# Ten-deep weight staging on one queue, a new split of the low-half rows between Vector and GpSimd, and per-tile gather semaphores

A Trainium2 kernel in raw Bass, reviewed for correctness before it was run.

## The reference

~~~python
import numpy as np
import jax
import jax.numpy as jnp
def _softmax(x, axis=-1):
    return jax.nn.softmax(x, axis=axis)
def _gelu(x):
    return jax.nn.gelu(x, approximate=True)
def _silu(x):
    return jax.nn.silu(x)
def _sigmoid(x):
    return jax.nn.sigmoid(x)
def _layernorm(x, axis=-1, eps=1e-05):
    m = jnp.mean(x, axis=axis, keepdims=True)
    v = jnp.var(x, axis=axis, keepdims=True)
    return (x - m) / jnp.sqrt(v + eps)
def _scatter_add(tgt, idx, src, axis=0):
    return tgt.at[idx].add(src)
def _segment_sum(src, seg, n):
    return jax.ops.segment_sum(src, seg, n)
kernel_name = 'mk_lm_tower_d1_tok_ids1024_r4_ae537c'
def setup_inputs(seed: int=0):
    np.random.seed(seed)
    _w = jnp.asarray
    def _rec_inputs():
        import jax
        import jax.numpy as jnp
        _rk = jax.random.key(seed)
        x = jax.random.randint(jax.random.fold_in(_rk, 1), (2, 2048), 0, 64, jnp.int32)
        return x
    x = _rec_inputs()
    def _L0_tok_setup():
        import jax, jax.numpy as jnp
        import numpy as np
        N_FFT = 64
        HOP = 64
        NUM_FREQ = N_FFT // 2 + 1
        def _stft_mag(sig, window):
            L = sig.shape[1]
            pad = N_FFT // 2
            x = jnp.pad(sig, ((0, 0), (pad, pad)), mode='reflect')
            n_frames = 1 + L // HOP
            idx = jnp.arange(n_frames)[:, None] * HOP + jnp.arange(N_FFT)[None, :]
            frames = x[:, idx] * window
            spec = jnp.fft.rfft(frames, axis=-1)
            r, im = (spec.real, spec.imag)
            m2 = r * r + im * im
            mag = jnp.where(m2 == 0, 0.0, jnp.sqrt(jnp.where(m2 == 0, 1.0, m2)))
            return (mag, n_frames)
        def _linear_interp_last(feat, out_len):
            in_len = feat.shape[-1]
            coord = jnp.clip((jnp.arange(out_len) + 0.5) * (in_len / out_len) - 0.5, 0.0, in_len - 1.0)
            i0 = jnp.floor(coord).astype(jnp.int32)
            i1 = jnp.minimum(i0 + 1, in_len - 1)
            w = (coord - i0).astype(feat.dtype)
            return feat[..., i0] * (1.0 - w) + feat[..., i1] * w
        key = jax.random.key(seed)
        k0, k1, k2 = jax.random.split(key, 3)
        B, L, V, d_model = (2, 256, 64, 256)
        d_emb = int(d_model * 0.7)
        d_stft = d_model - d_emb
        input_ids = jax.random.randint(k0, (B, L), 0, V)
        emb_table = jax.random.normal(k1, (V, d_emb), jnp.float32) * 0.02
        proj_w = jax.random.normal(k2, (d_stft, V * NUM_FREQ), jnp.float32) * 0.02
        proj_b = jnp.zeros((d_stft,), jnp.float32)
        n = jnp.arange(N_FFT, dtype=jnp.float32)
        window = 0.5 * (1.0 - jnp.cos(2.0 * jnp.pi * n / N_FFT))
        return {'input_ids': input_ids, 'emb_table': emb_table, 'proj_w': proj_w, 'proj_b': proj_b, 'window': window}
    _L0_tok_all = _L0_tok_setup()
    _L0_tok_in = {k: v for k, v in _L0_tok_all.items() if k in ('emb_table', 'proj_w', 'proj_b', 'window')}
    del _L0_tok_all
    def _L0_attn_setup():
        import jax, jax.numpy as jnp
        import numpy as np
        H = 256
        W_CTX = 2
        def _local_attention(x, Wq, bq, Wk, bk, Wv, bv):
            B, S, Hd = x.shape
            Q = x @ Wq + bq
            K = x @ Wk + bk
            V = x @ Wv + bv
            w = W_CTX
            win = 2 * w + 1
            idx = jnp.arange(S)[:, None] + jnp.arange(-w, w + 1)[None, :]
            valid = (idx >= 0) & (idx < S)
            idx_c = jnp.clip(idx, 0, S - 1)
            Kw = K[:, idx_c]
            Vw = V[:, idx_c]
            scores = jnp.einsum('bsh,bswh->bsw', Q, Kw) / jnp.sqrt(jnp.float32(Hd))
            scores = jnp.where(valid[None], scores, -jnp.inf)
            probs = jax.nn.softmax(scores, axis=-1)
            return jnp.einsum('bsw,bswh->bsh', probs, Vw)
        key = jax.random.key(seed)
        ks = jax.random.split(key, 7)
        B, S = (4, 512)
        sd = 1.0 / np.sqrt(H)
        inp = {'sequence_output': jax.random.normal(ks[0], (B, S, H), dtype=jnp.float32), 'Wq': jax.random.uniform(ks[1], (H, H), jnp.float32, -sd, sd), 'bq': jax.random.uniform(ks[2], (H,), jnp.float32, -sd, sd), 'Wk': jax.random.uniform(ks[3], (H, H), jnp.float32, -sd, sd), 'bk': jax.random.uniform(ks[4], (H,), jnp.float32, -sd, sd), 'Wv': jax.random.uniform(ks[5], (H, H), jnp.float32, -sd, sd), 'bv': jax.random.uniform(ks[6], (H,), jnp.float32, -sd, sd)}
        return inp
    _L0_attn_all = _L0_attn_setup()
    _L0_attn_in = {k: v for k, v in _L0_attn_all.items() if k in ('Wq', 'bq', 'Wk', 'bk', 'Wv', 'bv')}
    del _L0_attn_all
    def _L0_ffn_setup():
        import math
        import jax, jax.numpy as jnp
        import numpy as np
        E = 8
        K = 2
        CF = 1.25
        D = 256
        F = 512
        B, S = (4, 512)
        key = jax.random.key(seed)
        ks = jax.random.split(key, 8)
        sd = 1.0 / math.sqrt(D)
        sf = 1.0 / math.sqrt(F)
        return {'x': jax.random.normal(ks[0], (B, S, D), jnp.float32), 'router_w': jax.random.normal(ks[1], (D, E), jnp.float32) * sd, 'router_b': jnp.zeros((E,), jnp.float32), 'w1': jax.random.normal(ks[2], (E, D, F), jnp.float32) * sd, 'b1': jax.random.normal(ks[3], (E, F), jnp.float32) * 0.01, 'w2': jax.random.normal(ks[4], (E, F, D), jnp.float32) * sf, 'b2': jax.random.normal(ks[5], (E, D), jnp.float32) * 0.01}
    _L0_ffn_all = _L0_ffn_setup()
    _L0_ffn_in = {k: v for k, v in _L0_ffn_all.items() if k in ('router_w', 'router_b', 'w1', 'b1', 'w2', 'b2')}
    del _L0_ffn_all
    return {'x': x, 'L0_tok_emb_table': _L0_tok_in['emb_table'], 'L0_tok_proj_w': _L0_tok_in['proj_w'], 'L0_tok_proj_b': _L0_tok_in['proj_b'], 'L0_tok_window': _L0_tok_in['window'], 'L0_attn_Wq': _L0_attn_in['Wq'], 'L0_attn_bq': _L0_attn_in['bq'], 'L0_attn_Wk': _L0_attn_in['Wk'], 'L0_attn_bk': _L0_attn_in['bk'], 'L0_attn_Wv': _L0_attn_in['Wv'], 'L0_attn_bv': _L0_attn_in['bv'], 'L0_ffn_router_w': _L0_ffn_in['router_w'], 'L0_ffn_router_b': _L0_ffn_in['router_b'], 'L0_ffn_w1': _L0_ffn_in['w1'], 'L0_ffn_b1': _L0_ffn_in['b1'], 'L0_ffn_w2': _L0_ffn_in['w2'], 'L0_ffn_b2': _L0_ffn_in['b2']}
def reference(x, L0_tok_emb_table, L0_tok_proj_w, L0_tok_proj_b, L0_tok_window, L0_attn_Wq, L0_attn_bq, L0_attn_Wk, L0_attn_bk, L0_attn_Wv, L0_attn_bv, L0_ffn_router_w, L0_ffn_router_b, L0_ffn_w1, L0_ffn_b1, L0_ffn_w2, L0_ffn_b2):
    import jax
    import jax.numpy as jnp
    def _L0_tok_ref(input_ids, emb_table, proj_w, proj_b, window):
        import jax, jax.numpy as jnp
        import numpy as np
        N_FFT = 64
        HOP = 64
        NUM_FREQ = N_FFT // 2 + 1
        def _stft_mag(sig, window):
            L = sig.shape[1]
            pad = N_FFT // 2
            x = jnp.pad(sig, ((0, 0), (pad, pad)), mode='reflect')
            n_frames = 1 + L // HOP
            idx = jnp.arange(n_frames)[:, None] * HOP + jnp.arange(N_FFT)[None, :]
            frames = x[:, idx] * window
            spec = jnp.fft.rfft(frames, axis=-1)
            r, im = (spec.real, spec.imag)
            m2 = r * r + im * im
            mag = jnp.where(m2 == 0, 0.0, jnp.sqrt(jnp.where(m2 == 0, 1.0, m2)))
            return (mag, n_frames)
        def _linear_interp_last(feat, out_len):
            in_len = feat.shape[-1]
            coord = jnp.clip((jnp.arange(out_len) + 0.5) * (in_len / out_len) - 0.5, 0.0, in_len - 1.0)
            i0 = jnp.floor(coord).astype(jnp.int32)
            i1 = jnp.minimum(i0 + 1, in_len - 1)
            w = (coord - i0).astype(feat.dtype)
            return feat[..., i0] * (1.0 - w) + feat[..., i1] * w
        B, L = input_ids.shape
        V = emb_table.shape[0]
        word_embeds = emb_table[input_ids]
        sig = jax.nn.one_hot(input_ids, V, dtype=jnp.float32)
        sig = jnp.transpose(sig, (0, 2, 1)).reshape(B * V, L)
        mag, T = _stft_mag(sig, window)
        feat = mag.reshape(B, V, T, NUM_FREQ).transpose(0, 3, 1, 2)
        feat = feat.reshape(B, NUM_FREQ * V, T)
        up = _linear_interp_last(feat, L)
        stft_feat = jnp.transpose(up, (0, 2, 1))
        stft_enc = stft_feat @ proj_w.T + proj_b
        return jnp.concatenate([word_embeds, stft_enc], axis=-1)
    def _L0_attn_ref(sequence_output, Wq, bq, Wk, bk, Wv, bv):
        import jax, jax.numpy as jnp
        import numpy as np
        H = 256
        W_CTX = 2
        def _local_attention(x, Wq, bq, Wk, bk, Wv, bv):
            B, S, Hd = x.shape
            Q = x @ Wq + bq
            K = x @ Wk + bk
            V = x @ Wv + bv
            w = W_CTX
            win = 2 * w + 1
            idx = jnp.arange(S)[:, None] + jnp.arange(-w, w + 1)[None, :]
            valid = (idx >= 0) & (idx < S)
            idx_c = jnp.clip(idx, 0, S - 1)
            Kw = K[:, idx_c]
            Vw = V[:, idx_c]
            scores = jnp.einsum('bsh,bswh->bsw', Q, Kw) / jnp.sqrt(jnp.float32(Hd))
            scores = jnp.where(valid[None], scores, -jnp.inf)
            probs = jax.nn.softmax(scores, axis=-1)
            return jnp.einsum('bsw,bswh->bsh', probs, Vw)
        return _local_attention(sequence_output, Wq, bq, Wk, bk, Wv, bv)
    def _L0_ffn_ref(x, router_w, router_b, w1, b1, w2, b2):
        import math
        import jax, jax.numpy as jnp
        import numpy as np
        E = 8
        K = 2
        CF = 1.25
        D = 256
        F = 512
        B, S = (4, 512)
        b, s, d = x.shape
        xf = x.reshape(-1, d)
        T = b * s
        A = T * K
        cap = max(1, int(math.ceil(CF * A / E)))
        logits = xf @ router_w + router_b
        probs = jax.nn.softmax(logits, axis=-1)
        topk_p, topk_i = jax.lax.top_k(probs, K)
        topk_p = topk_p / jnp.clip(topk_p.sum(-1, keepdims=True), 1e-09)
        a_tok = jnp.repeat(jnp.arange(T), K)
        a_exp = topk_i.reshape(-1)
        a_w = topk_p.reshape(-1)
        order = jnp.argsort(a_exp)
        se, st, sw = (a_exp[order], a_tok[order], a_w[order])
        counts = jnp.bincount(se, length=E)
        starts = jnp.cumsum(counts) - counts
        rank = jnp.arange(A) - starts[se]
        keep = rank < cap
        slot = jnp.where(keep, se * cap + rank, E * cap)
        buf = jnp.zeros((E * cap + 1, d), x.dtype).at[slot].set(xf[st])
        buf = buf[:-1].reshape(E, cap, d)
        h = jax.nn.gelu(jnp.einsum('ecd,edf->ecf', buf, w1) + b1[:, None, :], approximate=False)
        eo = jnp.einsum('ecf,efd->ecd', h, w2) + b2[:, None, :]
        eo_flat = jnp.concatenate([eo.reshape(E * cap, d), jnp.zeros((1, d), x.dtype)], axis=0)
        w = jnp.where(keep, sw, 0.0)[:, None]
        out = jnp.zeros_like(xf).at[st].add(eo_flat[slot] * w)
        return out.reshape(b, s, d)
    h = _L0_tok_ref(x, L0_tok_emb_table, L0_tok_proj_w, L0_tok_proj_b, L0_tok_window)
    h = h + _L0_attn_ref(_layernorm(h, axis=-1), L0_attn_Wq, L0_attn_bq, L0_attn_Wk, L0_attn_bk, L0_attn_Wv, L0_attn_bv)
    h = h + _L0_ffn_ref(_layernorm(h, axis=-1), L0_ffn_router_w, L0_ffn_router_b, L0_ffn_w1, L0_ffn_b1, L0_ffn_w2, L0_ffn_b2)
    return h
_drawn_inputs = setup_inputs
def setup_inputs(seed=0):
    import zlib
    import numpy as np
    out = dict(_drawn_inputs(seed))
    spreads = {'L0_tok_proj_b': (0.0, 0.1), 'L0_ffn_router_b': (0.0, 0.1)}
    factors = {'L0_attn_Wq': 8.0,
     'L0_attn_bq': 38.272,
     'L0_attn_Wk': 8.0,
     'L0_attn_bk': 64.0,
     'L0_ffn_b1': 8.0,
     'L0_ffn_b2': 7.482}
    for name, (base, spread) in spreads.items():
        noise = np.random.default_rng([zlib.crc32(name.encode()), seed]).standard_normal(out[name].shape)
        drawn = base * np.exp(spread * noise) if base else spread * noise
        out[name] = jnp.asarray(drawn.astype(out[name].dtype))
    for name, factor in factors.items():
        out[name] = (out[name] * factor).astype(out[name].dtype)
    return out
~~~

## The kernel before

This version passed the check below.

Parts that the change does not touch are left out, as marked.

~~~python
from contextlib import ExitStack
import numpy as np
import concourse.bass as bass
from concourse import mybir
ALU = mybir.AluOpType
ACT = mybir.ActivationFunctionType
AX = mybir.AxisListType
F32 = mybir.dt.float32
F16 = mybir.dt.float16
BF16 = mybir.dt.bfloat16
I32 = mybir.dt.int32
P = 128
B, L = 2, 2048
TOK = B * L
V, NF, FR = 64, 33, 33
H, DE = 256, 179
DS = H - DE
NFP = 17
KZ = V + FR + 1
GRP, NG = 512, TOK // 512
NT = TOK // P
TPG = GRP // P
WCTX = 2
WIN = GRP + 2 * WCTX
KEYS = P + 2 * WCTX
HW = WIN // 2
OW = H + 8 + 1
E, FF = 8, 512
CAP = 1280
ST = CAP // P
HS = ST // 2
HALF = HS * P
CH = HALF // 2
NHALF = 2 * E
FT = FF // P
PAIRS0 = 10
PEEL = 3
TC = 8
XR = 4
EXTRA = 384
NV = 5
EPS = 1e-5
DFT_SCALE = 256.0
X_SCALE = 16.0
W_SCALE = 256.0
FRAMES_PER_BANK = 512 // (2 * NFP)
C_DFT = 0
C_IOTA = C_DFT + 4 * NFP
C_PART = C_IOTA + P
C_ID = C_PART + 1
C_TRI = C_ID + P
C_SUM = C_TRI + P
C_ROW97 = C_SUM + (NG // 2) ** 2
C_TILE = C_ROW97 + KZ
C_TOK = C_TILE + NT
C_RESET = C_TOK + NT
C_PREF = C_RESET + E * NT
NCONST = C_PREF + E
def wait(eng, sem, value):
    if isinstance(value, int) and value <= 0:
        return
    eng.wait_ge(sem, value)
def wait_apart(eng, sem, value):
# ... lines 64 to 66 left out
    if not isinstance(value, int):
        eng.nop(nofuse=True)
def at(ap, i):
    if isinstance(i, int):
        return ap[:, i]
    rest = " ".join("abc"[:len(ap.shape) - 2])
    return ap[:, bass.ds(i, 1)].rearrange(f"p o {rest} -> p (o {rest[0]}){rest[1:]}")
def build(nc, ids_frames, ids_win, window, emb, proj_w, proj_b, wq, wk, wv, bqk, bv, wr, br,
          w1, b1, w2, b2, consts, frames_of, masks, out):
    with ExitStack() as ctx:
        def sb(name, shape, dt=F32):
            return ctx.enter_context(nc.sbuf_tensor(name, shape, dt))
        def sem(name):
            return ctx.enter_context(nc.semaphore(name))
# ... lines 81 to 103 left out
        def carve(region, at, parts, dims, dt=F32, first=0):
            size = {F32: 4, I32: 4, F16: 2, BF16: 2}[dt]
            n = int(np.prod(dims))
            words = (n * size + 3) // 4
            ap = region[first:first + parts, at:at + words]
            if dt != F32:
                ap = ap.bitcast(dt)
            if len(dims) > 1:
                names = [f"d{i}" for i in range(len(dims))]
                ap = ap.rearrange(f"p ({' '.join(names)}) -> p {' '.join(names)}",
                                  **{m: d for m, d in zip(names[1:], dims[1:])})
            return ap
        onehot = carve(reg_h, 0, P, [B * FR, V], F16)
        sq = carve(reg_h, 2112, P, [B * FR, 2, NFP])
        sq_floor = carve(reg_h, 2112, P, [B * FR * NFP])
        m2 = carve(reg_h, 4356, P, [B * FR, NFP])
        root = carve(reg_h, 5478, P, [B * FR, NFP])
        mag = carve(reg_h, 6600, P, [NFP, B * FR])
        pw = carve(reg_a, 0, P, [NFP, DS])
        hc = reg_h[:, :].rearrange("p (t c) -> p t c", c=OW)
        hT = carve(reg_h, 0, P, [2, 2, FT, HALF], F16)
        y = carve(reg_h, 5120, P, [2, HS, H])
        gel = carve(reg_h, 7680, P, [2, CH])
        assert 7680 + 2 * CH <= NT * OW and 6600 + NFP * B * FR <= NT * OW
        zall = carve(reg_z, 0, KZ, [NG, WIN])
        ids = carve(reg_z, NG * WIN, V, [NG, WIN], I32)
        x2 = carve(reg_z, NG * WIN, P, [XR * TPG, 2 * H], F16)
        xg = carve(reg_z, 0, P, [2, HS, 2 * H], F16)
        xT = carve(reg_z, 2560, P, [2, 4, HALF], F16)
        stage = [carve(reg_h, 2 * FF * (n - 2), P, [2 * FF]) if 2 <= n < PAIRS0 else
                 carve(reg_w, 2 * FF * (n % 2), P, [2 * FF]) for n in range(2 * E)]
        oh_lo = carve(reg_w, 0, P, [P, NT], BF16)
        mask = carve(reg_a, 0, P, [4, TPG, KEYS])
        used = 4 * TPG * KEYS
        def work(parts, dims, dt=F32):
            nonlocal used
            ap = carve(reg_a, used, parts, dims, dt)
            used += (int(np.prod(dims)) * (2 if dt in (F16, BF16) else 4) + 3) // 4
            return ap
        u = work(KZ, [WIN])
        zq = work(KZ, [GRP])
# ... lines 145 to 189 left out
        win_s = sb("win_s", [P, 1])
        ids_f = carve(reg_h, 7722, P, [B * FR], I32)
        wd = carve(reg_h, 7788, P, [2, 2 * NFP])
        wd_hi = carve(reg_h, 7856, P, [2, 2 * NFP], F16)
        wd16 = carve(reg_h, 7890, P, [2, 2 * NFP], F16)
        bv_s = carve(reg_h, 8192, 1, [H])
        pbs = carve(reg_h, 8192, P, [DS])
        epsr = sb("epsr", [P, 1])
        r16 = sb("r16", [P, NT])
        hout = carve(reg_p, 0, P, [2, TPG, H])
        b2f = carve(reg_p, 0, 2, [E, H])
        bank = [ctx.enter_context(nc.psum_tensor(f"bank{i}", [P, 512], F32)) for i in range(8)]
        bank_s = [bank[0], bank[1]]
        x2_dram = nc.dram_tensor("x2_rows", [TOK, 2 * H], F16, kind="Internal").ap()
        inv_dram = nc.dram_tensor("inv_rows", [NG, WIN], F32, kind="Internal").ap()
        ld_con, ld_ids, ld_emb, ld_pw = sem("ld_con"), sem("ld_ids"), sem("ld_emb"), sem("ld_pw")
        ld_proj, ld_zc, ld_mask = sem("ld_proj"), sem("ld_zc"), sem("ld_mask")
        ld_win, ld_bias = sem("ld_win"), sem("ld_bias")
        ld_stage = [sem(f"ld_stage{k}") for k in range(PAIRS0)]
        ld_b2 = sem("ld_b2")
        wd_chain, wd_ready, oh_ready = sem("wd_chain"), sem("wd_ready"), sem("oh_ready")
        dft_done, sq_done, m2_done, root_done, mag_done = (sem(n) for n in (
            "dft_done", "sq_done", "m2_done", "root_done", "mag_done"))
        enc_done, t_zero, t_chain, ta_centred = sem("enc_done"), sem("t_zero"), sem("t_chain"), sem("ta_centred")
        tcT_done, tcT_ready = sem("tcT_done"), sem("tcT_ready")
        m_done, m_ready, q_done, k_done, qk_copied, qk_ready = (sem(n) for n in (
            "m_done", "m_ready", "q_done", "k_done", "qk_copied", "qk_ready"))
        v_done, v_chain, tb_centred, b_done, b_ready = (sem(n) for n in (
# ... lines 218 to 228 left out
        stats_ready, var_chain = sem("stats_ready"), sem("var_chain")
        hout_ready, scaled, pair_hi, stage_free = (sem(n) for n in (
            "hout_ready", "scaled", "pair_hi", "stage_free"))
        seed_ready, var_chain2, newton, x_hi, x_lo, low_chain, rows_sent = (sem(n) for n in (
            "seed_ready", "var_chain2", "newton", "x_hi", "x_lo", "low_chain", "rows_sent"))
        rt_chain, logits_ready, exps_ready, counts_ready, ranks_done, vals_ready = (sem(n) for n in (
            "rt_chain", "logits_ready", "exps_ready", "counts_ready", "ranks_done", "vals_ready"))
        eqs_ready, rhs_ready, tab_done, tab_copied, tab_chain, table_ready = (sem(n) for n in (
            "eqs_ready", "rhs_ready", "tab_done", "tab_copied", "tab_chain", "table_ready"))
        idx_ready, xt_done, xt_ready, l1_done, gelu_done, hi_ready, lo_ready = (sem(n) for n in (
            "idx_ready", "xt_done", "xt_ready", "l1_done", "gelu_done", "hi_ready", "lo_ready"))
        y_done, y_ready, b2_hi, b2_ready, misc_ready = (sem(n) for n in (
            "y_done", "y_ready", "b2_hi", "b2_ready", "misc_ready"))
        hout_sent = [sem(f"hout_sent{j}") for j in range(2)]
        gathered = [sem(f"gathered{j}") for j in range(2)]
        scattered = [sem(f"scattered{j}") for j in range(2)]
        gidx = sb("gidx", [P, 2, HS], I32)
        sidx = sb("sidx", [P, 2, HS], I32)
        iota_f = con[:, C_IOTA:C_IOTA + P]
        part_f = con[:, C_PART:C_PART + 1]
        ident = con[:, C_ID:C_ID + P]
        w1_v = w1.rearrange("e (k p) f -> p e k f", p=P)
        w2_v = w2.rearrange("e (k p) f -> p e k f", p=P)
        def load_stage(eng, n):
            src, k = ((w1_v, 2), (w2_v, FT))[n % 2]
            eng.dma_start(stage[n].rearrange("p (k c) -> p k c", k=k), src[:, n // 2, :, :]
                          ).then_inc(ld_stage[n if n < PAIRS0 else n % 2], 16)
        block = ctx.enter_context(nc.Block())
        chunks = [(c, min(FRAMES_PER_BANK, B * FR - c)) for c in range(0, B * FR, FRAMES_PER_BANK)]
        dft_bank = [bank[4], bank[5], bank[6], bank[7], bank[0]]
        @block.sync
        def _(sp):
            for half in range(2):
                sp.dma_start(ids_f[64 * half:64 * half + 64, :], ids_frames).then_inc(ld_ids, 16)
                sp.dma_start(win_s[64 * half:64 * half + 64, :], window).then_inc(ld_ids, 16)
            sp.dma_start(con[:, :], consts).then_inc(ld_con, 16)
            sp.dma_start(ids, ids_win.partition_broadcast(V)).then_inc(ld_win, 16)
# ... lines 266 to 268 left out
            for dst, src in ((wq_s, wq), (wk_s, wk), (wv_s, wv), (wr_s[:, :, :], wr)):
                sp.dma_start(dst, src.rearrange("(k p) n -> p k n", p=P)).then_inc(ld_proj, 16)
            sp.dma_start(bqk_s[:, :, :], bqk).then_inc(ld_proj, 16)
            sp.dma_start(bv_s, bv).then_inc(ld_proj, 16)
            sp.dma_start(br_s[:, :], br.partition_broadcast(P)).then_inc(ld_proj, 16)
            sp.dma_start(b1s[:, :, :], b1).then_inc(ld_bias, 16)
            load_stage(sp, 0)
            load_stage(sp, 1)
            sp.wait_ge(enc_done, 1)
            for n in range(2, PAIRS0):
                load_stage(sp, n)
            sp.dma_start(mask, masks).then_inc(ld_mask, 16)
            for n in (PAIRS0, PAIRS0 + 1):
                sp.wait_ge(stage_free, n - PAIRS0 + 1)
                load_stage(sp, n)
            sp.wait_ge(zm_used, NG)
            sp.dma_start(inv_std[KZ - 1:KZ, :, :], frames_of[FR:FR + 1, 0:2, :]).then_inc(one_landed, 16)
            def send_inverse(half):
                sp.wait_ge(rinv_ready, half + 1)
                sp.dma_start(inv_dram[half * (NG // 2):(half + 1) * (NG // 2), :],
                             rinv.rearrange("p h w -> p (h w)")).then_inc(rows_sent, 16)
                sp.wait_ge(rows_sent, 16 * (half + 1))
            def spread_inverse(g):
                wait(sp, u_ready, 2 * (g - 1))
                wait(sp, inv_landed, 16 * g)
                src = inv_dram[g:g + 1, :] if isinstance(g, int) else inv_dram[bass.ds(g, 1), :]
                dst = inv_std[0:KZ - 1, g % 2, :] if isinstance(g, int) else \
                    inv_std[0:KZ - 1, bass.ds(g % 2, 1), :].rearrange("p o w -> p (o w)")
                sp.dma_start(dst, src.partition_broadcast(KZ - 1)).then_inc(inv_landed, 16)
            def send_residual(i, j):
                g = 2 * i + j
                wait_apart(sp, hout_ready, (g + 1) * TPG)
                sp.dma_start(out[bass.ds(g * TPG, TPG), :, :].rearrange("t p c -> p t c"),
                             hout[:, j, :, :]).then_inc(hout_sent[j], 16)
            def send_rows(g):
                wait_apart(sp, x_lo, (g + 1) * TPG)
                wait_apart(sp, rows_sent, 16 * (g + 2))
                sp.dma_start(x2_dram.rearrange("(t p) c -> p t c", p=P)[:, bass.ds(g * TPG, TPG), :],
                             x2[:, bass.ds((g % XR) * TPG, TPG), :]).then_inc(rows_sent, 16)
            send_inverse(0)
            spread_inverse(0)
# ... lines 310 to 326 left out
        def _(pool):
            nc.gpsimd.memset(ta[:, :, :], 0.0).then_inc(t_zero, 1)
            nc.gpsimd.memset(tb[:, :, :], 0.0).then_inc(t_zero, 1)
            nc.gpsimd.memset(sixteen[:, :], X_SCALE).then_inc(t_zero, 1)
            def pair_low(n):
                dst = (w1s, w2s)[n % 2]
                pool.wait_ge(pair_hi, n + 1)
                nc.gpsimd.tensor_tensor(dst[:, 1, n // 2, :, :].rearrange("p k c -> p (k c)"), stage[n],
                                        dst[:, 0, n // 2, :, :].rearrange("p k c -> p (k c)"),
                                        ALU.subtract).then_inc(stage_free, 1)
            def inverse(g):
                pool.wait_ge(seed_ready, g + 1)
                r = seed.bitcast(F32)
                k = 13 * g
                for it in range(3):
                    if it:
                        pool.wait_ge(newton, k)
                    nc.gpsimd.tensor_tensor(root_t, r, r, ALU.mult).then_inc(newton, 1)
                    pool.wait_ge(newton, k + 1)
                    nc.gpsimd.tensor_tensor(root_t, root_t, var2, ALU.mult).then_inc(newton, 1)
                    pool.wait_ge(newton, k + 2)
                    nc.gpsimd.tensor_scalar(root_t, root_t, -0.5, 1.5, ALU.mult, ALU.add).then_inc(newton, 1)
                    pool.wait_ge(newton, k + 3)
                    nc.gpsimd.tensor_tensor(root_a, r, root_t, ALU.mult).then_inc(newton, 1)
                    r = root_a
                    k = k + 4
                pool.wait_ge(newton, k)
                dst = r16[:, TPG * g:TPG * (g + 1)] if isinstance(g, int) else r16[:, bass.ds(TPG * g, TPG)]
                nc.gpsimd.tensor_tensor(dst, root_a, sixteen[:, :], ALU.mult).then_inc(newton, 1)
            def residual(g, j):
                pool.wait_ge(hc_ready, (g + 1) * TPG)
                wait(pool, hout_sent[j], 8 * (g - j))
                for t in range(TPG):
                    row = at(hc, g * TPG + t)
                    nc.gpsimd.tensor_tensor(hout[:, j, t, :], row[:, 0:H],
                                            row[:, OW - 1:OW].to_broadcast([P, H]), ALU.add).then_inc(hout_ready, 1)
            for n in range(PAIRS0):
                pair_low(n)
            for g in range(PEEL):
                pair_low(PAIRS0 + 2 * g)
                inverse(g)
                pair_low(PAIRS0 + 2 * g + 1)
                residual(g, g % 2)
            for g in range(PEEL, NG):
                inverse(g)
                residual(g, g % 2)
            for n in range(TPG * (NG - 2), NT):
                row = x2[:, n % (XR * TPG), :]
                k = n - TPG * (NG - 2)
                pool.wait_ge(x_hi, n + 1)
                pool.wait_ge(x_lo, n)
                nc.gpsimd.tensor_scalar(low_tmp, hc[:, n, 0:H], r16[:, n:n + 1], None,
                                        ALU.mult).then_inc(low_chain, 1)
                pool.wait_ge(low_chain, k + 1)
                nc.gpsimd.tensor_tensor(row[:, H:2 * H], low_tmp, row[:, 0:H],
                                        ALU.subtract).then_inc(x_lo, 1)
            def gather(e, h):
                k = 2 * e + h
                pool.wait_ge(table_ready, e + 1)
                wait(pool, gathered[h], 80 * e)
                cols = tok_idx[:, e, HS * h:HS * h + HS] if isinstance(e, int) else \
                    tok_idx[:, bass.ds(e, 1), HS * h:HS * h + HS].rearrange("p o s -> p (o s)")
                nc.gpsimd.tensor_copy(gidx[:, h, :], cols).then_inc(idx_ready, 1)
                wait(pool, xt_done, HS * (k - 1))
                return k
            def send_gather(h, count):
                wait_apart(pool, idx_ready, count)
                for s in range(HS):
                    nc.gpsimd.indirect_dma_start(
                        out=xg[:, h, s, :], out_offset=None, in_=x2_dram,
                        in_offset=bass.IndirectOffsetOnAxis(ap=gidx[:, h, s:s + 1], axis=0)).then_inc(gathered[h], 16)
            def scatter(e, h, count):
                k = 2 * e + h
                wait(pool, scattered[h], 80 * e)
                cols = tok_idx[:, e, HS * h:HS * h + HS] if isinstance(e, int) else \
                    tok_idx[:, bass.ds(e, 1), HS * h:HS * h + HS].rearrange("p o s -> p (o s)")
                nc.gpsimd.tensor_copy(sidx[:, h, :], cols).then_inc(idx_ready, 1)
                if h == 0:
                    wait(pool, scattered[1], 80 * e)
                pool.wait_ge(idx_ready, count)
                for s in range(HS):
                    wait_apart(pool, y_ready, HS * k + s + 1)
                    nc.gpsimd.indirect_dma_start(
                        out=out.rearrange("t p c -> (t p) c"),
                        out_offset=bass.IndirectOffsetOnAxis(ap=sidx[:, h, s:s + 1], axis=0),
                        in_=y[:, h, s, :], in_offset=None, compute_op=ALU.add).then_inc(scattered[h], 16)
            pool.wait_ge(rows_sent, 16 * (NG + 2))
            for k in range(4):
                gather(k // 2, k % 2)
                send_gather(k % 2, k + 1)
            for j in range(2):
                pool.wait_ge(hout_sent[j], 8 * NG)
            def step(i, more):
                base = 4 + 4 * i
                scatter(i, 0, base + 1)
                if more:
# ... lines 423 to 425 left out
                    send_gather(1, base + 3)
                scatter(i, 1, base + (4 if more else 2))
            step(0, True)
            with pool.Fori(1, E - 2) as i:
                step(i, True)
            for i in (E - 2, E - 1):
                base = 4 + 4 * (E - 2) + 2 * (i - (E - 2))
                scatter(i, 0, base + 1)
                scatter(i, 1, base + 2)
            for h in range(2):
                pool.wait_ge(scattered[h], 80 * E)
        @block.scalar
        def _(act):
            for b in range(B):
                act.wait_ge(t_zero, 1)
                act.dma_start(ta[0:V, b, 0:DE], emb).then_inc(ld_emb, 16)
            def pair_high(n):
                act.wait_ge(ld_stage[n if n < PAIRS0 else n % 2],
                            16 if n < PAIRS0 else 16 * ((n - PAIRS0) // 2 + 2))
                nc.scalar.activation(stage[n], stage[n], ACT.Copy, scale=W_SCALE).then_inc(scaled, 1)
                act.wait_ge(scaled, n + 1)
                nc.scalar.activation((w1s, w2s)[n % 2][:, 0, n // 2, :, :].rearrange("p k c -> p (k c)"), stage[n],
                                     ACT.Copy).then_inc(pair_hi, 1)
                if PAIRS0 < n < 2 * E - 1:
                    act.wait_ge(stage_free, n)
                    load_stage(act, n + 1)
            for c, (first, n) in enumerate(chunks):
                act.wait_ge(dft_done, c + 1)
                nc.scalar.activation(sq[:, first:first + n, :, :].rearrange("p f r j -> p (f r j)"),
                                     dft_bank[c][:, 0:n * 2 * NFP], ACT.Square).then_inc(sq_done, 1)
            act.wait_ge(m2_done, 2)
            nc.scalar.activation(root.rearrange("p f j -> p (f j)"), sq_floor, ACT.Sqrt,
                                 scale=1.0 / DFT_SCALE ** 2).then_inc(root_done, 1)
            pair_high(0)
            pair_high(1)
            act.wait_ge(m_done, 1)
            nc.scalar.activation(mall[:, :, :].rearrange("p b k -> p (b k)"), bank[5][0:KZ, 0:B * KZ],
                                 ACT.Copy).then_inc(m_ready, 1)
            pair_high(2)
            act.wait_ge(q_done, 1)
            nc.scalar.activation(qT[:, :, :, :].rearrange("p j b k -> p (j b k)"), bank[6][:, 0:2 * B * KZ],
                                 ACT.Copy).then_inc(qk_copied, 1)
            act.wait_ge(k_done, 1)
            nc.scalar.activation(kT[:, :, :, :].rearrange("p j b k -> p (j b k)"), bank[7][:, 0:2 * B * KZ],
                                 ACT.Copy).then_inc(qk_copied, 1)
            pair_high(3)
            pair_high(4)
            act.wait_ge(b_done, 1)
            nc.scalar.activation(ball[:, :, :].rearrange("p b k -> p (b k)"), bank[4][0:KZ, 0:B * KZ],
                                 ACT.Copy, scale=H ** -0.5).then_inc(b_ready, 1)
            for half in range(2):
                for n in range(5 + 3 * half, min(8 + 3 * half, PAIRS0)):
                    pair_high(n)
                act.wait_ge(zm_used, NG // 2 * (half + 1))
                wait(act, rinv_ready, half)
                for hf in range(2):
                    nc.scalar.activation(sd[:, hf, :], bank[2 + hf][0:NG // 2, 0:HW], ACT.Sqrt, scale=1.0 / H,
                                         bias=epsr[0:NG // 2, 0:1]).then_inc(sd_ready, 1)
            def copy_g(g):
                act.wait_ge(g_done, g + 1)
                wait(act, s_done, g)
# ... lines 487 to 505 left out
                                     ACT.Copy).then_inc(prT_ready, 1)
            def rows_high(g):
                act.wait_ge(newton, 13 * (g + 1))
                wait_apart(act, rows_sent, 16 * (g - XR + 3))
                for t in range(TPG):
                    n, to = TPG * g + t, (g % XR) * TPG + t
                    scale = r16[:, n:n + 1] if isinstance(n, int) else r16[:, bass.ds(n, 1)]
                    nc.scalar.activation(at(x2, to)[:, 0:H], at(hc, n)[:, 0:H], ACT.Copy,
                                         scale=scale).then_inc(x_hi, 1)
            def attend(g, peeled=False):
                num = isinstance(g, int)
                more, more2 = not num or g + 1 < NG, not num or g + 2 < NG
                act.wait_ge(mix_done, g + 1)
                wait(act, o_done, TPG * g)
                nc.scalar.activation(yT, bank[2][0:KZ, :], ACT.Copy).then_inc(mix_ready, 1)
                if more:
                    copy_ut(g + 1)
                if peeled:
                    pair_high(PAIRS0 + 2 * g)
                    if g == 0:
                        act.wait_ge(stage_free, PAIRS0)
                for t in range(TPG):
                    if more:
                        exps(g + 1, t)
                    n = TPG * g + t
                    wait_apart(act, o_done, n + 1)
                    nc.scalar.activation(at(hc, n), bank[6 + t % 2][:, 0:OW], ACT.Copy).then_inc(hc_ready, 1)
                if more:
                    copy_prT(g + 1)
                if more2:
                    copy_g(g + 2)
                if not num or g >= 1:
                    rows_high(g - 1)
                if peeled:
                    pair_high(PAIRS0 + 2 * g + 1)
            copy_g(0)
            copy_ut(0)
            for t in range(TPG):
                exps(0, t)
            copy_prT(0)
            copy_g(1)
            for g in range(PEEL):
                attend(g, True)
            with act.Fori(PEEL, NG - 2) as g:
                attend(g)
            attend(NG - 2)
            attend(NG - 1)
            rows_high(NG - 1)
            act.wait_ge(logits_ready, 1)
            nc.scalar.activation(rt[1].rearrange("p e t -> p (e t)"), rt[0].rearrange("p e t -> p (e t)"),
                                 ACT.Exp).then_inc(exps_ready, 1)
            def rows_T(k, par, tiles=range(HS)):
                for s in tiles:
                    act.wait_ge(xt_done, HS * k + s + 1)
                    if s == 0:
                        wait(act, l1_done, 8 * (k - 1))
                    tx = bank[(HS * par + s) % 2][:, 0:256].bitcast(F16).rearrange("p (c n) -> p c n", c=4)
                    nc.scalar.activation(xT[:, par, :, s * P:(s + 1) * P], tx, ACT.Copy).then_inc(xt_ready, 1)
            def gelus(e, par):
                for f in range(FT):
                    for c in range(2):
                        n = 8 * (2 * e + par) + 2 * f + c
                        act.wait_ge(l1_done, n + 1)
                        wait_apart(act, lo_ready, n - 1)
                        bias = b1s[:, e, f:f + 1] if isinstance(e, int) else \
                            b1s[:, bass.ds(e, 1), f:f + 1].rearrange("p o f -> p (o f)")
                        nc.scalar.activation(gel[:, c, :], bank[2 + c][:, 0:CH], ACT.Gelu, bias=bias,
                                             scale=1.0 / (X_SCALE * W_SCALE)).then_inc(gelu_done, 1)
            def weighted(e, par, more):
# ... lines 575 to 577 left out
                for s in range(HS):
                    if more:
                        rows_T(k + 2, par, (s,))
                    wait_apart(act, y_done, HS * k + s + 1)
                    col = HS * par + s
                    w_ = tok_w[:, e, col:col + 1] if isinstance(e, int) else \
# ... lines 584 to 601 left out
        def _(dve):
# ... lines 603 to 673 left out
            def times_z(g):
# ... lines 675 to 678 left out
                for hf in range(2):
                    nc.vector.tensor_tensor(to[:, hf, :], bank[bk + hf][0:KZ, 0:HW],
                                            zall[:, g, hf * HW:(hf + 1) * HW], ALU.mult).then_inc(zm_ready, 1)
            def invert(half):
                dve.wait_ge(sd_ready, 2 * (half + 1))
                wait(dve, rows_sent, 16 * half)
                nc.vector.reciprocal(rinv.rearrange("p h w -> p (h w)"),
                                     sd.rearrange("p h w -> p (h w)")).then_inc(rinv_ready, 1)
# ... lines 687 to 732 left out
            def variance(g):
# ... lines 734 to 746 left out
                nc.vector.tensor_scalar(seed, var2.bitcast(I32), -0.5, float(0x5f3759df), ALU.mult,
                                        ALU.add).then_inc(seed_ready, 1)
            def rows_low(g, tiles):
                for t in tiles:
                    n, to = TPG * g + t, (g % XR) * TPG + t
# ... lines 752 to 754 left out
                    nc.vector.scalar_tensor_tensor(row[:, H:2 * H], at(hc, n)[:, 0:H], scale, row[:, 0:H],
                                                   ALU.mult, ALU.subtract).then_inc(x_lo, 1)
            def attend(g):
                num = isinstance(g, int)
                more, more2, low = not num or g + 1 < NG, not num or g + 2 < NG, not num or g >= 2
# ... lines 760 to 771 left out
                if low:
                    rows_low(g - 2, (2, 3))
            normed(0)
            dve.wait_ge(lr_done, 1)
# ... lines 776 to 782 left out
            normed(1)
            queries(0)
            probs(0)
            for g in range(PEEL):
                attend(g)
            with dve.Fori(PEEL, NG - 2) as g:
                attend(g)
            attend(NG - 2)
            attend(NG - 1)
            dve.wait_ge(newton, 13 * NG)
            def et(v):
                return v.unsqueeze(1).to_broadcast([P, E, NT])
            def te(a):
                return a.rearrange("p e t -> p t e")
            steps = [0]
            def step(ins):
                ins.then_inc(rt_chain, 1)
                steps[0] += 1
                return steps[0]
# ... lines 802 to 891 left out
            dve.wait_ge(vals_ready, 3)
            def of(ap, e):
                one = slice(e, e + 1) if isinstance(e, int) else bass.ds(e, 1)
                if len(ap.shape) == 3:
# ... lines 896 to 908 left out
            def table(e):
# ... lines 910 to 919 left out
                ts(of(tok_w[:, :, :], e), tab[:, 2, :], 1.0 / (X_SCALE * W_SCALE), None, ALU.mult
                   ).then_inc(table_ready, 1)
            dve.wait_ge(stage_free, 2 * E)
            spread(0)
            table(0)
# ... lines 925 to 935 left out
            def pairs(e, par):
                for f in range(FT):
                    for c in range(2):
                        n = 8 * (2 * e + par) + 2 * f + c
                        dve.wait_ge(gelu_done, n + 1)
                        if f == 0 and c == 0:
                            wait(dve, y_done, HS * (2 * e + par - 1))
                        cols = slice(c * CH, (c + 1) * CH)
                        ts(hT[:, par, 0, f, cols], gel[:, c, :], X_SCALE, None, ALU.mult).then_inc(hi_ready, 1)
# ... lines 945 to 962 left out
        def _(pe):
# ... lines 964 to 1055 left out
            def table_times_u(g):
                pe.wait_ge(u_ready, 2 * (g + 1))
                wait(pe, g_ready, g)
                mm(bank[4][0:KZ, :], bcur, u[:, WCTX:WCTX + GRP], start=True, stop=True).then_inc(g_done, 1)
            def scores(g):
                pe.wait_ge(g_ready, g + 1)
# ... lines 1062 to 1083 left out
            def mix(g):
# ... lines 1085 to 1092 left out
                last.then_inc(mix_done, 1)
            def residual(g):
                pe.wait_ge(mix_ready, g + 1)
                pe.wait_ge(zq_ready, g + 1)
                ta_b, tb_b = at(ta, g // (NG // B)), at(tb, g // (NG // B))
                for t in range(TPG):
                    wait(pe, hc_ready, TPG * g + t - 1)
                    mm(bank[6 + t % 2][:, 0:OW], zq[:, t * P:(t + 1) * P], ta_b, start=True, stop=False)
                    mm(bank[6 + t % 2][:, 0:OW], yT[:, t * P:(t + 1) * P], tb_b, start=False,
                       stop=True).then_inc(o_done, 1)
            def attend(g):
                num = isinstance(g, int)
                more, more2 = not num or g + 1 < NG, not num or g + 2 < NG
# ... lines 1106 to 1116 left out
            table_times_u(1)
            for g in range(PEEL):
                attend(g)
            with pe.Fori(PEEL, NG - 2) as g:
                attend(g)
            attend(NG - 2)
            attend(NG - 1)
            pe.wait_ge(counts_ready, 1)
            pe.wait_ge(misc_ready, 7)
            cb = count_b.rearrange("p e t -> p (e t)")
            mm(bank[0][:, 0:E * NT], ones_b[:, :], cb, start=True, stop=True)
            mm(bank[0][:, E * NT:2 * E * NT], tri_b[:, :], cb, start=True, stop=True).then_inc(ranks_done, 1)
            def table(e):
                wait(pe, tab_copied, e)
                for t in range(NT):
                    if t % TC == 0:
                        pe.wait_ge(rhs_ready, (NT // TC + 1) * e + 2 + t // TC)
                    last = mm(bank[6][:, 0:NV * ST], oh_lo[:, :, t],
                              rhs_t.rearrange("p v s t -> p (v s) t")[:, :, t], start=(t == 0), stop=(t == NT - 1))
                last.then_inc(tab_done, 1)
            pe.wait_ge(vals_ready, 3)
            table(0)
            table(1)
            def rows_T(k, par, tiles=range(HS)):
                for s in tiles:
                    if s == 0:
                        pe.wait_ge(gathered[par], 80 * (k // 2 + 1))
                    wait(pe, xt_ready, HS * k + s - 1)
                    tx = bank[(HS * par + s) % 2][:, 0:256].bitcast(F16)
                    for c in range(4):
                        last = nc.tensor.transpose(tx[:, c * P:(c + 1) * P], xg[:, par, s, c * P:(c + 1) * P],
                                                   ident16[:, :])
                    last.then_inc(xt_done, 1)
            def w_cols(w_s, part, e, kt, c0, n):
                if isinstance(e, int):
                    return w_s[:, part, e, kt, c0:c0 + n]
                return w_s[:, part, bass.ds(e, 1), kt, c0:c0 + n].rearrange("p o c -> p (o c)")
            def layer1(e, par):
                k = 2 * e + par
                pe.wait_ge(xt_ready, HS * (k + 1))
                for f in range(FT):
                    for c in range(2):
                        wait(pe, gelu_done, 8 * k + 2 * f + c - 1)
                        for kt in range(2):
                            for wp, xp in ((0, 0), (0, 1), (1, 0)):
                                last = mm(bank[2 + c][:, 0:CH], w_cols(w1s, wp, e, kt, f * P, P),
                                          xT[:, par, 2 * xp + kt, c * CH:(c + 1) * CH],
                                          start=(kt == 0 and wp == 0 and xp == 0), stop=(kt == 1 and wp == 1))
                        last.then_inc(l1_done, 1)
            def layer2(e, par, more):
                k = 2 * e + par
                pe.wait_ge(lo_ready, 8 * (k + 1))
                for s in range(HS):
                    if more:
                        rows_T(k + 2, par, (s,))
                    bk = bank[4 + (HS * par + s) % 2][:, 0:H]
                    wait(pe, y_ready, HS * k + s - 1)
                    for f in range(FT):
                        for hp, wp in ((0, 0), (0, 1), (1, 0)):
                            mm(bk, hT[:, par, hp, f, s * P:(s + 1) * P], w_cols(w2s, wp, e, f, 0, H),
                               start=(f == 0 and hp == 0 and wp == 0), stop=False)
                    b2_e = b2s[:, e, :] if isinstance(e, int) else \
                        b2s[:, bass.ds(e, 1), :].rearrange("p o c -> p (o c)")
                    mm(bk, ones16[:, :], b2_e, start=False, stop=True).then_inc(y_done, 1)
            pe.wait_ge(stage_free, 2 * E)
            pe.wait_ge(misc_ready, 7)
            rows_T(0, 0)
# ... lines 1184 to 1199 left out
def constants():
# ... lines 1201 to 1211 left out
    con[:, C_DFT:C_DFT + 4 * NFP] = np.tile(dft.reshape(V, -1), (2, 1))
# ... lines 1213 to 1246 left out
def kernel(**inputs):
# ... lines 1248 to 1272 left out
    aps = [nc.dram_tensor(name, v.shape, mybir.dt.from_np(v.dtype), kind="ExternalInput").ap()
           for name, v in arrays.items()]
    out = nc.dram_tensor("out", (NT, P, H), F32, kind="ExternalOutput").ap()
# ... lines 1276 to 1279 left out
~~~

## The change

All sixteen expert weight pairs are now staged through ten slots, with every reload issued from the sync queue, so that splitting weights into high and low halves finishes before the first attention group writes `hc`. GpSimd is thereby freed from weight work inside the group loop. The Vector engine takes over the low halves of group `NG - 2`, leaving only the last group to GpSimd. Each gathered tile gets its own semaphore, so that TensorE can start transposing tile `s` as soon as that tile lands.

~~~diff
--- before.py
+++ after.py
@@ -32,9 +32,9 @@
 HALF = HS * P
 CH = HALF // 2
 NHALF = 2 * E
 FT = FF // P
-PAIRS0 = 10
+STAGES = 10
 PEEL = 3
 TC = 8
 XR = 4
 EXTRA = 384
@@ -129,10 +129,11 @@
         ids = carve(reg_z, NG * WIN, V, [NG, WIN], I32)
         x2 = carve(reg_z, NG * WIN, P, [XR * TPG, 2 * H], F16)
         xg = carve(reg_z, 0, P, [2, HS, 2 * H], F16)
         xT = carve(reg_z, 2560, P, [2, 4, HALF], F16)
-        stage = [carve(reg_h, 2 * FF * (n - 2), P, [2 * FF]) if 2 <= n < PAIRS0 else
-                 carve(reg_w, 2 * FF * (n % 2), P, [2 * FF]) for n in range(2 * E)]
+        stage = [carve(reg_w, 2 * FF * n, P, [2 * FF]) if n < 2 else
+                 carve(reg_h, 2 * FF * (n - 2), P, [2 * FF]) for n in range(STAGES)]
+        stage += stage[:2 * E - STAGES]
         oh_lo = carve(reg_w, 0, P, [P, NT], BF16)
         mask = carve(reg_a, 0, P, [4, TPG, KEYS])
         used = 4 * TPG * KEYS
         def work(parts, dims, dt=F32):
@@ -204,9 +205,9 @@
         inv_dram = nc.dram_tensor("inv_rows", [NG, WIN], F32, kind="Internal").ap()
         ld_con, ld_ids, ld_emb, ld_pw = sem("ld_con"), sem("ld_ids"), sem("ld_emb"), sem("ld_pw")
         ld_proj, ld_zc, ld_mask = sem("ld_proj"), sem("ld_zc"), sem("ld_mask")
         ld_win, ld_bias = sem("ld_win"), sem("ld_bias")
-        ld_stage = [sem(f"ld_stage{k}") for k in range(PAIRS0)]
+        ld_stage = [sem(f"ld_stage{k}") for k in range(STAGES)]
         ld_b2 = sem("ld_b2")
         wd_chain, wd_ready, oh_ready = sem("wd_chain"), sem("wd_ready"), sem("oh_ready")
         dft_done, sq_done, m2_done, root_done, mag_done = (sem(n) for n in (
             "dft_done", "sq_done", "m2_done", "root_done", "mag_done"))
@@ -239,9 +240,9 @@
             "idx_ready", "xt_done", "xt_ready", "l1_done", "gelu_done", "hi_ready", "lo_ready"))
         y_done, y_ready, b2_hi, b2_ready, misc_ready = (sem(n) for n in (
             "y_done", "y_ready", "b2_hi", "b2_ready", "misc_ready"))
         hout_sent = [sem(f"hout_sent{j}") for j in range(2)]
-        gathered = [sem(f"gathered{j}") for j in range(2)]
+        gathered = [[sem(f"gathered{j}_{s}") for s in range(HS)] for j in range(2)]
         scattered = [sem(f"scattered{j}") for j in range(2)]
         gidx = sb("gidx", [P, 2, HS], I32)
         sidx = sb("sidx", [P, 2, HS], I32)
         iota_f = con[:, C_IOTA:C_IOTA + P]
@@ -251,9 +252,9 @@
         w2_v = w2.rearrange("e (k p) f -> p e k f", p=P)
         def load_stage(eng, n):
             src, k = ((w1_v, 2), (w2_v, FT))[n % 2]
             eng.dma_start(stage[n].rearrange("p (k c) -> p k c", k=k), src[:, n // 2, :, :]
-                          ).then_inc(ld_stage[n if n < PAIRS0 else n % 2], 16)
+                          ).then_inc(ld_stage[n % STAGES], 16)
         block = ctx.enter_context(nc.Block())
         chunks = [(c, min(FRAMES_PER_BANK, B * FR - c)) for c in range(0, B * FR, FRAMES_PER_BANK)]
         dft_bank = [bank[4], bank[5], bank[6], bank[7], bank[0]]
         @block.sync
@@ -274,13 +275,13 @@
             sp.dma_start(b1s[:, :, :], b1).then_inc(ld_bias, 16)
             load_stage(sp, 0)
             load_stage(sp, 1)
             sp.wait_ge(enc_done, 1)
-            for n in range(2, PAIRS0):
+            for n in range(2, STAGES):
                 load_stage(sp, n)
             sp.dma_start(mask, masks).then_inc(ld_mask, 16)
-            for n in (PAIRS0, PAIRS0 + 1):
-                sp.wait_ge(stage_free, n - PAIRS0 + 1)
+            for n in range(STAGES, 2 * E):
+                sp.wait_ge(stage_free, n - STAGES + 1)
                 load_stage(sp, n)
             sp.wait_ge(zm_used, NG)
             sp.dma_start(inv_std[KZ - 1:KZ, :, :], frames_of[FR:FR + 1, 0:2, :]).then_inc(one_landed, 16)
             def send_inverse(half):
@@ -359,21 +360,16 @@
                 for t in range(TPG):
                     row = at(hc, g * TPG + t)
                     nc.gpsimd.tensor_tensor(hout[:, j, t, :], row[:, 0:H],
                                             row[:, OW - 1:OW].to_broadcast([P, H]), ALU.add).then_inc(hout_ready, 1)
-            for n in range(PAIRS0):
+            for n in range(2 * E):
                 pair_low(n)
-            for g in range(PEEL):
-                pair_low(PAIRS0 + 2 * g)
-                inverse(g)
-                pair_low(PAIRS0 + 2 * g + 1)
-                residual(g, g % 2)
-            for g in range(PEEL, NG):
+            for g in range(NG):
                 inverse(g)
                 residual(g, g % 2)
-            for n in range(TPG * (NG - 2), NT):
+            for n in range(TPG * (NG - 1), NT):
                 row = x2[:, n % (XR * TPG), :]
-                k = n - TPG * (NG - 2)
+                k = n - TPG * (NG - 1)
                 pool.wait_ge(x_hi, n + 1)
                 pool.wait_ge(x_lo, n)
                 nc.gpsimd.tensor_scalar(low_tmp, hc[:, n, 0:H], r16[:, n:n + 1], None,
                                         ALU.mult).then_inc(low_chain, 1)
@@ -382,9 +378,10 @@
                                         ALU.subtract).then_inc(x_lo, 1)
             def gather(e, h):
                 k = 2 * e + h
                 pool.wait_ge(table_ready, e + 1)
-                wait(pool, gathered[h], 80 * e)
+                for s in range(HS):
+                    wait(pool, gathered[h][s], 16 * e)
                 cols = tok_idx[:, e, HS * h:HS * h + HS] if isinstance(e, int) else \
                     tok_idx[:, bass.ds(e, 1), HS * h:HS * h + HS].rearrange("p o s -> p (o s)")
                 nc.gpsimd.tensor_copy(gidx[:, h, :], cols).then_inc(idx_ready, 1)
                 wait(pool, xt_done, HS * (k - 1))
@@ -393,9 +390,9 @@
                 wait_apart(pool, idx_ready, count)
                 for s in range(HS):
                     nc.gpsimd.indirect_dma_start(
                         out=xg[:, h, s, :], out_offset=None, in_=x2_dram,
-                        in_offset=bass.IndirectOffsetOnAxis(ap=gidx[:, h, s:s + 1], axis=0)).then_inc(gathered[h], 16)
+                        in_offset=bass.IndirectOffsetOnAxis(ap=gidx[:, h, s:s + 1], axis=0)).then_inc(gathered[h][s], 16)
             def scatter(e, h, count):
                 k = 2 * e + h
                 wait(pool, scattered[h], 80 * e)
                 cols = tok_idx[:, e, HS * h:HS * h + HS] if isinstance(e, int) else \
@@ -439,17 +436,13 @@
             for b in range(B):
                 act.wait_ge(t_zero, 1)
                 act.dma_start(ta[0:V, b, 0:DE], emb).then_inc(ld_emb, 16)
             def pair_high(n):
-                act.wait_ge(ld_stage[n if n < PAIRS0 else n % 2],
-                            16 if n < PAIRS0 else 16 * ((n - PAIRS0) // 2 + 2))
+                act.wait_ge(ld_stage[n % STAGES], 16 * (n // STAGES + 1))
                 nc.scalar.activation(stage[n], stage[n], ACT.Copy, scale=W_SCALE).then_inc(scaled, 1)
                 act.wait_ge(scaled, n + 1)
                 nc.scalar.activation((w1s, w2s)[n % 2][:, 0, n // 2, :, :].rearrange("p k c -> p (k c)"), stage[n],
                                      ACT.Copy).then_inc(pair_hi, 1)
-                if PAIRS0 < n < 2 * E - 1:
-                    act.wait_ge(stage_free, n)
-                    load_stage(act, n + 1)
             for c, (first, n) in enumerate(chunks):
                 act.wait_ge(dft_done, c + 1)
                 nc.scalar.activation(sq[:, first:first + n, :, :].rearrange("p f r j -> p (f r j)"),
                                      dft_bank[c][:, 0:n * 2 * NFP], ACT.Square).then_inc(sq_done, 1)
@@ -473,9 +466,9 @@
             act.wait_ge(b_done, 1)
             nc.scalar.activation(ball[:, :, :].rearrange("p b k -> p (b k)"), bank[4][0:KZ, 0:B * KZ],
                                  ACT.Copy, scale=H ** -0.5).then_inc(b_ready, 1)
             for half in range(2):
-                for n in range(5 + 3 * half, min(8 + 3 * half, PAIRS0)):
+                for n in (range(5, 8), range(8, 12))[half]:
                     pair_high(n)
                 act.wait_ge(zm_used, NG // 2 * (half + 1))
                 wait(act, rinv_ready, half)
                 for hf in range(2):
@@ -511,20 +504,18 @@
                     n, to = TPG * g + t, (g % XR) * TPG + t
                     scale = r16[:, n:n + 1] if isinstance(n, int) else r16[:, bass.ds(n, 1)]
                     nc.scalar.activation(at(x2, to)[:, 0:H], at(hc, n)[:, 0:H], ACT.Copy,
                                          scale=scale).then_inc(x_hi, 1)
-            def attend(g, peeled=False):
+            def attend(g):
                 num = isinstance(g, int)
                 more, more2 = not num or g + 1 < NG, not num or g + 2 < NG
                 act.wait_ge(mix_done, g + 1)
                 wait(act, o_done, TPG * g)
                 nc.scalar.activation(yT, bank[2][0:KZ, :], ACT.Copy).then_inc(mix_ready, 1)
                 if more:
                     copy_ut(g + 1)
-                if peeled:
-                    pair_high(PAIRS0 + 2 * g)
-                    if g == 0:
-                        act.wait_ge(stage_free, PAIRS0)
+                if num and g == 0:
+                    act.wait_ge(stage_free, 2 * E)
                 for t in range(TPG):
                     if more:
                         exps(g + 1, t)
                     n = TPG * g + t
@@ -535,18 +526,20 @@
                 if more2:
                     copy_g(g + 2)
                 if not num or g >= 1:
                     rows_high(g - 1)
-                if peeled:
-                    pair_high(PAIRS0 + 2 * g + 1)
+            pair_high(12)
             copy_g(0)
+            pair_high(13)
             copy_ut(0)
+            pair_high(14)
             for t in range(TPG):
                 exps(0, t)
+            pair_high(15)
             copy_prT(0)
             copy_g(1)
             for g in range(PEEL):
-                attend(g, True)
+                attend(g)
             with act.Fori(PEEL, NG - 2) as g:
                 attend(g)
             attend(NG - 2)
             attend(NG - 1)
@@ -788,8 +781,9 @@
             with dve.Fori(PEEL, NG - 2) as g:
                 attend(g)
             attend(NG - 2)
             attend(NG - 1)
+            rows_low(NG - 2, range(TPG))
             dve.wait_ge(newton, 13 * NG)
             def et(v):
                 return v.unsqueeze(1).to_broadcast([P, E, NT])
             def te(a):
@@ -1138,10 +1132,9 @@
             table(0)
             table(1)
             def rows_T(k, par, tiles=range(HS)):
                 for s in tiles:
-                    if s == 0:
-                        pe.wait_ge(gathered[par], 80 * (k // 2 + 1))
+                    pe.wait_ge(gathered[par][s], 16 * (k // 2 + 1))
                     wait(pe, xt_ready, HS * k + s - 1)
                     tx = bank[(HS * par + s) % 2][:, 0:256].bitcast(F16)
                     for c in range(4):
                         last = nc.tensor.transpose(tx[:, c * P:(c + 1) * P], xg[:, par, s, c * P:(c + 1) * P],
~~~

## The check

The check is the build for the chip, then a run in the instruction-level simulator with its race detector on. The run must end, and the outputs must be finite and agree with the reference within bounds. The ways it can end:

A. it passes
B. a data race: two accesses to the same memory (SBUF, PSUM or DRAM) that nothing orders, a PSUM bank conflict among them
C. a semaphore race: a wait that different increments can meet, or an increment or clear that is not ordered with a wait and can change what the wait sees
D. deadlock or hang: instructions wait on each other for ever, whether the build finds the cycle, the simulator stops, or the run times out
E. NaN or inf turns up in an output or on the way
F. wrong values: finite, but they differ from the reference by more than the check allows
G. a read of memory that was never written or still holds another tile's data, or an access out of bounds
H. the build refuses the kernel: no space, an operand or instruction that the hardware rules do not allow, or a check of the builder such as low-precision accumulation
I. the chip stops the program with an error

## The review, before the run

**Staging slots.** `stage += stage[:2 * E - STAGES]` maps pairs 10 and 11 to `reg_w` and pairs 12 to 15 to `reg_h` words 0 to 4095.
- A reload of pair n waits for `stage_free >= n - STAGES + 1`, which means `pair_low(n - 10)` has finished. GpSimd ran that only after `pair_hi >= n - 9`, so ScalarE has also finished with the slot.
- Each `ld_stage[n % STAGES]` receives 16, then 32. The second load cannot be issued until the first wait has been passed, so neither wait can be met by the other load.
- `pair_high` runs 0–4, 5–7, 8–11, then 12, 13, 14, 15. That order is ascending, so the `scaled` and `pair_hi` counts hold.

**Reuse of `reg_h` by `hc`.** This is the serious aliasing. Pair 12 lies over `hc` tiles 0–3, and pair 15 reaches tile 15. The only guard is `act.wait_ge(stage_free, 2 * E)` in `attend(0)`. It stands before the first `hc` copy and now covers all 16 pairs. The visible writers of `hc` are these ScalarE copies, so one wait there is enough. `oh_lo` over `reg_w` comes late in the Vector stream. GpSimd finishes every pair before `inverse(0)`, and Vector waits for `newton` 13·8 as well as `stage_free` 16.

**Deadlock.**
- Sync now needs `stage_free` 6 before its `zm_used` wait. That needs `pair_high(5)`, which ScalarE runs before its own first `zm_used` wait.
- `pair_high(10)` and `pair_high(11)` need `stage_free` 1 and 2, from pairs done much earlier.
- GpSimd now runs all 16 `pair_low` before `inverse(0)`. The last needs `pair_high(15)`, placed before `copy_prT(0)`. The work before it on ScalarE (`copy_g(0)`, `copy_ut(0)`, `exps(0, t)`) needs PE, Vector and sync, but nothing later from GpSimd.
- ScalarE's wait for 16 follows `pair_high(15)` in its own stream, so no cycle forms.

**Low halves.**
- Vector handles groups 0–5 inside `attend(2..7)`, then `rows_low(NG - 2, range(TPG))`, giving 28 increments of `x_lo`.
- GpSimd starts at n = 28 with `pool.wait_ge(x_lo, n)`, so its four increments come strictly after Vector's. `send_rows(6)` waits for 28 and `send_rows(7)` for 32.
- `k = n - TPG * (NG - 1)` restarts `low_chain` at 0, which matches the shorter loop. `low_tmp` is reused only after the previous subtract has raised `x_lo`.
- Ring slot 2 was last read by the group 2 send. `rows_high(6)` waits for `rows_sent` 16·5, which is two inverse sends plus groups 0–2, and `x_hi` would carry that order to Vector.
- `rows_high(6)` needs `newton` 91, which needs `variance(6)`. Vector has issued that by the end of `attend(7)`, so the new call cannot starve itself.

**Gathers.**
- Each `gathered[h][s]` rises by 16 per expert. `gather` checks all five at `16 * e` before overwriting `gidx`; PE waits for `16 * (k // 2 + 1)` for exactly the tile it transposes.
- Reuse of `xg` is still held by `xt_done` at `HS * (k - 1)`, so PE has passed its wait before the next increment can be issued.
- The loop adds register-valued waits, five in a row before a `tensor_copy`. Earlier code already placed two there, and three in `scatter`.
- Eight semaphores are added. The visible declarations, with an allowance for the omitted ones, stay well below the 256 that the Trainium skill's overview page gives.

**Numerics.** The same product and subtraction serve group 6, with the Vector form already used for groups 0–5. Weight scaling is unchanged.

**Least trust.** The omitted lines 752–754 of `rows_low` must contain the `x_hi` wait; the earlier groups, which passed, needed the same wait. A leftover `PAIRS0` or whole-list `gathered` in an omitted line would stop the build. The run of register waits in `gather` is the other build risk.

Chances: A 83%, B 5%, C 2%, D 4%, E 0.5%, F 1.5%, G 1%, H 2.5%, I 0.5%.

Forecast: A

## The result

The version passed the check.

## Why

The run shows that the whole version passes. No run leaves out a part, so each slip below is "not run" and is derived from the code.

**Slots over `hc`.** Pairs 12 to 15 now load into `stage[2]` to `stage[5]`, which are words 0 to 4095 of `reg_h`. An `hc` tile is 265 words, so these pairs overlap tiles 0 to 15. In ScalarE's stream `pair_high(15)` comes first, then `act.wait_ge(stage_free, 2 * E)` in `attend(0)`, then the first `hc` copy. A `stage_free` of 16 means GpSimd has read every staged pair. Had the old bound of 10 stayed, the copies could have overwritten pairs still being split. Had the wait stood before `pair_high(15)`, ScalarE would have waited for a `pair_low(15)` that itself waits for `pair_hi` 16, and both would have stopped.

**Reloads on sync.** Sync issues loads 10 to 15 behind `sp.wait_ge(stage_free, n - STAGES + 1)`, so `pair_low(n - 10)` has finished with the slot. The largest of these waits is 6. It needs `pair_high(5)`, which ScalarE runs before its first `zm_used` wait. So, in the printed code, these reload waits do not hold the inverse sends on sync behind work that depends on those sends. The wait `16 * (n // STAGES + 1)` asks for 16 on the first load of a slot and 32 on the second. Only slots 0 to 5 have a second load.

**GpSimd order.** All 16 `pair_low` calls now precede `inverse(0)`. The last needs `pair_high(15)`, placed before `copy_prT(0)`. In the printed code, what ScalarE waits for ahead of that point is not produced by GpSimd's group loop.

**Low halves.** Vector covers groups 0 to 5 inside `attend(2)` to `attend(7)`, which is 24 increments of `x_lo`. The added `rows_low(NG - 2, range(TPG))` brings this to 28. GpSimd starts at n = 28 with `pool.wait_ge(x_lo, n)`, so the two writers follow one another, and the total of 32 is what `send_rows(7)` needs. `k` was rebased together with the loop. With the old base, `k` would start at 4 and the first `low_chain` wait would ask for 5 after one increment, which is a hang.

**Ring reuse.** Group 6 uses ring slot 2. `rows_high(6)` waits for `rows_sent` 80, which counts two inverse sends and the row sends of groups 0 to 2.

**Gathers.** Five gathers of a half are in flight together. With one semaphore the only sound wait was the full count, 80 for each expert. The DMA page of the Trainium skill says that completions are not first-in-first-out and that two transfers sharing a semaphore can fill each other's count. The change gives each tile its own semaphore, and PE waits for `16 * (k // 2 + 1)` on the tile it transposes. `gather` waits for all five at `16 * e` before it rewrites `gidx`, and `xt_done` protects `xg`. Keeping one semaphore and waiting for `16 * (s + 1)` would have let another tile's completion satisfy the wait.

**Not settled.** Lines 752–754, where Vector's `x_hi` wait would be expected, are left out, as are lines 423–425 of the gather step. The run supports them only as part of the whole. Nothing shows whether the change is faster.

## On a chip

The pass does not show timing, so it is open whether earlier transposes or weight splitting off the group loop gain anything on a chip. It also leaves open the accuracy of the real Exp, Sqrt and Gelu tables: the Trainium skill's page on ScalarE activation tables describes them as piecewise cubics with per-function error bounds, and nothing shown compares them with the simulator.

## The review in hindsight

The forecast was right. The deciding step was to map pairs 12 to 15 onto `hc` tiles and find that `act.wait_ge(stage_free, 2 * E)` stands after `pair_high(15)` and before the first `hc` copy; that one placement settles the race over `hc` and the deadlock that a misplaced wait would bring. Counting `x_lo` to 28 and 32 closed the handover between Vector and GpSimd in the same way.

One sentence is too broad: "Each `ld_stage[n % STAGES]` receives 16, then 32." With 16 pairs in ten slots only slots 0 to 5 are loaded twice; slots 6 to 9 stop at 16. No wait asks those slots for 32, so the conclusion stands.

## What to carry to other kernels

When staging slots are remapped onto memory with a later owner, work out in words which new slots overlap that owner, then check that its first write waits for the last reader of every one of them, and that the wait stands after the work it depends on in its own stream. When a loop moves from one engine to another, recount every semaphore base taken from the loop start. To consume several in-flight DMAs one at a time, give each its own semaphore, because partial counts on a shared one do not say which transfer has landed.
